# A change to a kernel

A Trainium2 kernel in raw Bass. Each change is traced through the code before it is run; then its result is given, and at the end why.

## The inputs

From the reference program:

~~~python
kernel_name = 'mk_flamingo_gated_d2_seqx_r2_a54e1a'
~~~

The reference program's inputs, by name, type and shape:

~~~text
x: float32 [8, 224, 512]
ctx_1024: float32 [8, 750, 512]
mask_BxSxS2_bf1: bool [8, 224, 750]
g_xattn: float32 [2]
g_ffn: float32 [2]
L0_xattn_Wq: float32 [512, 512]
L0_xattn_Wk: float32 [512, 512]
L0_xattn_Wv: float32 [512, 512]
L0_xattn_Wo: float32 [512, 512]
L0_ffn_w1: float32 [2048, 512]
L0_ffn_conv_w: float32 [2048, 1, 3]
L0_ffn_conv_b: float32 [2048]
L0_ffn_w2: float32 [512, 2048]
L1_xattn_Wq: float32 [512, 512]
L1_xattn_Wkv: float32 [512, 1024]
L1_xattn_Wo: float32 [512, 512]
L1_ffn_w_gate: float32 [1408, 512]
L1_ffn_w_up: float32 [1408, 512]
L1_ffn_w_down: float32 [512, 1408]
~~~

## The kernel

This version passes the check below. Parts that the changes do not touch are left out, as marked.

~~~python
from contextlib import ExitStack
import concourse.bass as bass
from concourse import mybir
F32 = mybir.dt.float32
BF16 = mybir.dt.bfloat16
I32 = mybir.dt.int32
U8 = mybir.dt.uint8
ALU = mybir.AluOpType
ACT = mybir.ActivationFunctionType
AX = mybir.AxisListType
P = 128
B, S, D, M = 8, 224, 512, 750
HALF = S // 2
KC = D // P
# ... lines 15 to 17 left out
EPS = 1e-5
MASKED = 2.0 ** 100
SPLIT_TERMS = ((0, 0), (0, 1), (1, 0))
class Chain:
    def __init__(self, eng, sem):
        self.eng, self.sem, self.base, self.k = eng, sem, 0, 0
    def link(self, ins):
        ins.then_inc(self.sem, 1)
        self.k += 1
        self.eng.wait_ge(self.sem, self.base + self.k)
    def enter_loop(self, i, per_turn):
        self.before = self.base + self.k
        self.per_turn = per_turn
        self.base, self.k = i * per_turn + self.before, 0
    def leave_loop(self, turns):
        assert self.k == self.per_turn, ("links in a turn", self.k)
        self.base, self.k = self.before + turns * self.per_turn, 0
def inverse_root(link, v, y, t):
    nc_v = link.nc.vector
    link(nc_v.tensor_scalar(v, v, EPS, None, ALU.add))
    link(nc_v.tensor_scalar(t.bitcast(I32), v.bitcast(I32), 1, None, ALU.logical_shift_right))
    link(nc_v.tensor_scalar(y.bitcast(I32), t.bitcast(I32), -1.0, float(0x5F3759DF), ALU.mult, ALU.add))
    for _ in range(3):
        link(nc_v.scalar_tensor_tensor(t, y, -0.5, y, ALU.mult, ALU.mult))
        link(nc_v.tensor_tensor(t, t, v, ALU.mult))
        link(nc_v.scalar_tensor_tensor(y, t, 1.5, y, ALU.add, ALU.mult))
class Linker:
    def __init__(self, nc, chain):
        self.nc, self.chain = nc, chain
    def __call__(self, ins):
        self.chain.link(ins)
class Item:
    def __init__(self, index, parity, last=None):
        self.index, self.parity, self.number = index, parity, last
    def __add__(self, n):
        if self.number is not None:
            return Item(self.index + n, (self.parity + n) % 2, self.number + n)
        return Item(self.index + n, (self.parity + n) % 2)
    def __eq__(self, other):
        return self.number is not None and self.number == other.number
    def exists(self):
        return self.number is None or 0 <= self.number < B
def cross_attention(nc, tag, x_in, x_out, ctx_t, weights, gate, masks, H):
    DK = D // H
    HC = H // KC
    G = HC // 2
    GROUPS = H // G
    VW = 2 * DK + 1
    scale = float(DK) ** -0.5
    stacked = DK == 32
    H2 = H // 2
    def quarter_units(q, b):
        kq = b + 1 if q < 3 else b + 2
        cc = (q + 1) % KC
# ... lines 72 to 103 left out
    def prologue_steps(b):
        steps = [("X", 0, b), ("X", 1, b)]
        for cc in range(KC):
            steps += [("K", (cc, 0), b), ("K", (cc, 1), b), ("Q", cc, b)]
        for h in range(H):
# ... lines 109 to 112 left out
            if h == H2 + 1:
                steps += [("M", 0, b)]
        return steps + [("M", 1, b), ("K", (0, 0), b + 1), ("K", (0, 1), b + 1), ("Q", 0, b + 1)]
    with ExitStack() as ctx:
        def sb(name, shape, dt):
            return ctx.enter_context(nc.sbuf_tensor(f"{tag}_{name}", shape, dt))
        def pb(name, shape):
            return ctx.enter_context(nc.psum_tensor(f"{tag}_{name}", shape, F32))
        def sem(name):
            return ctx.enter_context(nc.semaphore(f"{tag}_{name}"))
        q_dram = nc.dram_tensor(f"{tag}_q", (KC, 2, P, S), BF16, kind="Internal").ap()
        k_dram = nc.dram_tensor(f"{tag}_k", (KC, 2, P, M), BF16, kind="Internal").ap()
        w_sb = sb("w", [P, 4, 2, KC, D], BF16)
        c32 = sb("c32", [P, KC, MK], F32)
        chl = sb("chl", [P, 2, KC, M], BF16)
        k_tmp = sb("k_tmp", [P, 2, 2, M], BF16)
        q_tmp = sb("q_tmp", [P, 2, 2, S], BF16)
        k_st = sb("k_st", [P, 2, 16 * M], BF16)
        q_st = sb("q_st", [P, 2, 16 * S], BF16)
        v_st = sb("v_st", [P, 2, NJ, H, VW], BF16)
        p32 = sb("p32", [P, 2, NJ * S], F32)
        p_hl = sb("p_hl", [P, 2, 2, NJ * S], BF16)
        xin = sb("xin", [HALF, 2, D], F32)
        xn = sb("xn", [HALF, 2, D], F32)
# ... lines 137 to 151 stand in the diff
        ident = sb("ident", [P, P], F32)
        if masks:
            ident_b = sb("ident_b", [P, P], BF16)
            carrier = sb("carrier", [P, 2], F32)
            mask8 = sb("mask8", [HALF, 2, M], U8)
# ... lines 157 to 165 left out
        def fresh_queries(bank, k):
            t = bank.rearrange("p (c s) -> p c s", c=KC)
            return t[:, :, 0 if k == 0 else 2 * P - S:P]
        def maxima_banks(b, h, s):
            return (sm, psum[:, 0:2, :], psum[:, 2:4, :])[(2 * h + s) % 3] if b.number == 0 else sm
        w_in = [sem(f"w_in{n}") for n in range(4)]
        g_in, ctx_in, x_in_s, xres_in = sem("g_in"), sem("ctx_in"), sem("x_in"), sem("xres_in")
        st_in = [sem(f"st_in{c}") for c in range(KC)]
        m_in = [sem(f"m_in{g}") for g in range(2)]
        out_sent = sem("out_sent")
        kq_sent = sem("kq_sent")
        sp_steps = sem("sp_steps")
        preset = sem("preset")
        w_hi, w_lo, gate_ready = sem("w_hi"), sem("w_lo"), sem("gate_ready")
        ctx_hi, ctx_split = sem("ctx_hi"), sem("ctx_split")
        xn_ready = sem("xn_ready")
# ... lines 182 to 187 stand in the diff
            mask_in, maskT_in, mask_ready = sem("mask_in"), sem("maskT_in"), sem("mask_ready")
        N_ST_DMA = 6
        mid = Item(3, 1)
        UBODY = sum(len(quarter_units(q, b) + last_unit(q, b)) for q, b in ((2, mid), (3, mid), (0, mid + 1), (1, mid + 1)))
        PAIRS = (B - 2) // 2
        class Units:
            def __init__(self, per_row=UBODY):
                self.base, self.k, self.per_row, self.start = 0, 0, per_row, 0
            def next(self):
                self.k += 1
                return self.base + self.k
            def bank(self):
                return banks[:, (self.start + self.k) % 2, :]
            def enter_loop(self, i):
                self.before = self.base + self.k
                self.base, self.k, self.start = self.before + i * (2 * self.per_row), 0, self.before
            def leave_loop(self):
                assert self.k == 2 * self.per_row, (self.k, self.per_row)
                self.base, self.k = self.before + PAIRS * 2 * self.per_row, 0
        def walk(engine_loop, quarter, prologue, on_enter, on_leave):
            first = Item(0, 0, 0)
            prologue(first)
            quarter(0, first)
            quarter(1, first)
            with engine_loop(0, PAIRS) as i:
                on_enter(i)
                for n in range(2):
                    b = Item(i * 2 + n, n)
                    for q in (2, 3):
                        quarter(q, b)
                    for q in (0, 1):
                        quarter(q, b + 1)
            on_leave()
            for n in (B - 2, B - 1):
                b = Item(n, n % 2, n)
                for q in (2, 3):
                    quarter(q, b)
                for q in (0, 1):
                    quarter(q, b + 1)
# ... lines 227 to 238 left out
        def _(sp):
            def load_weights():
                for n in range(4):
                    stage = k_st[:, n // 2, :].bitcast(F32)[:, (n % 2) * KC * D:(n % 2 + 1) * KC * D]
                    sp.dma_start(stage.rearrange("p (c n) -> p c n", c=KC),
                                 weights[n].rearrange("(c p) n -> p c n", p=P)).then_inc(w_in[n], 16)
            sp.dma_start(g_sb[:, :], gate.partition_broadcast(P)).then_inc(g_in, 16)
            units = Units()
            n_sent = Units(KC)
            def value(v):
                return v if isinstance(v, int) else sp.snap(v)
            def settle():
                sp.sem_inc(sp_steps, 1)
            def load_ctx(b, kh):
                at = 0 if b.number == 0 else value(b.index)
                if not (b.number == 0 and kh == 0):
                    sp.wait_ge(ctx_split, value(b.index * 2 + kh))
# ... lines 256 to 258 left out
            def load_x(b):
                if b.number == 0:
                    at = 0
                else:
                    at = value(b.index)
                    sp.wait_ge(xn_ready, at)
# ... lines 265 to 280 left out
            def load_residual(b):
# ... lines 282 to 284 left out
                sp.dma_start(xo[:, :, :], x_in[bass.ds(at, 1), :, :, :].rearrange(
                    "o s p d -> p (o s) d")).then_inc(xres_in, 16)
            def store(b, s, n_done):
                at, n_done = value(b.index), value(n_done)
                sp.wait_ge(unit_done, n_done)
                settle()
                sp.dma_start(x_out[bass.ds(at, 1), s:s + 1, :, :].rearrange(
                    "o s p d -> p (o s d)"), xo[:, s, :]).then_inc(out_sent, 16)
            def send_k(cc, n_done):
                sp.wait_ge(unit_done, n_done)
                sp.dma_start(k_dram[cc].rearrange("a p m -> p a m"), k_tmp[:, cc % 2, :, :]).then_inc(kq_sent, 16)
            def send_q_and_regroup(b, cc, n_done):
                n_done, n_both = value(n_done), value(n_sent.next() * 32)
                n_used = value((b.index - 1) * H + (cc + 1) * HC)
                sp.wait_ge(unit_done, n_done)
                sp.dma_start(q_dram[cc].rearrange("a p s -> p a s"), q_tmp[:, cc % 2, :, :]).then_inc(kq_sent, 16)
                sp.wait_ge(kq_sent, n_both)
                if b.number is None or b.number >= 2:
                    settle()
                    sp.wait_ge(st_ready, n_used)
                for stack, tmp, width, parts in ((k_st, k_dram, M, (0, 1, 0)), (q_st, q_dram, S, (0, 0, 1))):
                    for (row, col), part in zip(((0, 0), (32, 0), (64, 0)) if stacked else ((0, 0), (64, 0), (0, 8)),
                                                parts):
                        c0 = col + cc * HC
                        sp.dma_start(stack[row:row + DK, b.parity, c0 * width:(c0 + HC) * width].rearrange(
                            "p (h n) -> p h n", h=HC), tmp[cc, part].rearrange(
                            "(h p) n -> p h n", h=HC)).then_inc(st_in[cc], 16)
            def move_maxima(b, g, n_done):
                sp.wait_ge(unit_done, n_done)
                for part in range(3):
                    c0 = (0 if stacked else 8) + g * H2
                    dst = q_st[m_row + part:m_row + part + 1, b.parity, c0 * S:(c0 + H2) * S]
                    sp.dma_start(dst.rearrange("o (h s) -> o h s", h=H2),
                                 m_parts[:, g, part, :]).then_inc(m_in[g], 16)
            def after_unit(unit):
                kind, k, b = unit
                n = units.next()
                if kind == "K" and k[1] == 1:
                    send_k(k[0], value(n))
                elif kind == "Q":
                    send_q_and_regroup(b, k, n)
                elif kind == "M":
                    move_maxima(b, k, n)
                elif kind == "OP":
                    store(b, k, n)
            def prologue(b):
                load_x(b + 1)
                load_ctx(b + 1, 0)
                for step in prologue_steps(b):
                    if step[0] == "heads":
                        if step[1] == 0:
                            load_masks(b + 1)
                        continue
                    if step == ("M", 1, b):
                        load_ctx(b + 1, 1)
                    after_unit(step)
            def quarter(q, b):
# ... lines 342 to 353 left out
            row = Item(0, 0, 0)
            load_x(row)
            load_ctx(row, 0)
            load_weights()
            load_ctx(row, 1)
            load_masks(row)
            sp.wait_ge(w_hi, 4)
            sp.wait_ge(w_lo, 4)
            def enter(i):
                units.enter_loop(i)
                n_sent.enter_loop(i)
            def leave():
                units.leave_loop()
                n_sent.leave_loop()
            walk(sp.Fori, quarter, prologue, enter, leave)
            sp.wait_ge(out_sent, B * 2 * 16 + 1)
        @block.gpsimd
        def _(pool):
            chain = Chain(pool, pool_own)
# ... lines 373 to 378 stand in the diff
            pool.wait_ge(w_lo, 4)
            ones = k_st[m_row:m_row + 3, :, 0:16 * M] if stacked else k_st[m_row:m_row + 3, :, 8 * M:16 * M]
            nc.gpsimd.memset(ones, 1.0).then_inc(preset, 1)
# ... lines 382 to 397 stand in the diff
            act.wait_ge(g_in, 16)
            nc.scalar.activation(tg[:, :], g_sb[:, :], ACT.Tanh).then_inc(gate_ready, 1)
            def split_weights():
                for n in range(4):
                    act.wait_ge(w_in[n], 16)
                    stage = k_st[:, n // 2, :].bitcast(F32)[:, (n % 2) * KC * D:(n % 2 + 1) * KC * D]
                    nc.scalar.activation(w_sb[:, n, 0, :, :].rearrange("p c n -> p (c n)"), stage,
                                         ACT.Copy).then_inc(w_hi, 1)
            def split_ctx(b, kh, after):
                if after is not None:
                    act.wait_ge(unit_mm, after)
                act.wait_ge(ctx_in, (b.index * 2 + kh + 1) * 16)
                nc.scalar.activation(chl[:, 0, :, kh * MK:(kh + 1) * MK], c32[:, :, :], ACT.Copy).then_inc(ctx_hi, 1)
            def mask_bias(b):
                if masks:
                    act.wait_ge(mask_in, (b.index + 1) * 16)
                    if b.number is None or b.number >= 2:
                        act.wait_ge(sm_done, (b.index - 1) * (2 * H))
                    nc.scalar.activation(mask_b[:, b.parity, :, :], mask8[:, :, :], ACT.Copy, scale=MASKED,
                                         bias=-MASKED).then_inc(mask_ready, 1)
            def mask_bias_t(b):
                if masks:
                    act.wait_ge(maskT_in, (b.index + 1) * 16)
                    if b.number is None or b.number >= 2:
                        act.wait_ge(st_ready, b.index * H)
                    nc.scalar.activation(maskT_b[:, b.parity, :, :], maskT8[:, :, :], ACT.Copy, scale=MASKED,
                                         bias=-MASKED).then_inc(mask_ready, 1)
            def unit_hi_part(unit):
                kind, k, b = unit
                if unit[:2] == ("K", (0, 0)) and b.number != 0:
# ... lines 428 to 433 stand in the diff
                    if b.number is None or b.number > 0 or cc >= 2:
                        moved = b.index + 1 if cc >= 2 else b.index
                        act.wait_ge(st_in[(cc - 2) % KC], moved * (N_ST_DMA * 16))
                    ins = nc.scalar.activation(k_tmp[:, cc % 2, 0, kh * MK:(kh + 1) * MK], bank[:, 0:MK], ACT.Copy)
                elif kind == "Q":
                    ins = nc.scalar.activation(q_tmp[:, k % 2, 0, :], bank[:, 0:S], ACT.Copy)
                elif kind == "V":
                    if k == 0 and (b.number is None or b.number >= 2):
                        act.wait_ge(pv_done, (b.index - 1) * H)
                    ins = nc.scalar.activation(v_st[0:MC, b.parity, k, :, 0:DK],
                                               bank[0:MC, :].rearrange("p (h d) -> p h d", h=H), ACT.Copy)
                elif kind == "X":
                    ins = nc.scalar.activation(xnT[:, 0, :, k * HALF:(k + 1) * HALF],
                                               bank[:, 0:KC * HALF].rearrange("p (c s) -> p c s", c=KC), ACT.Copy)
                elif kind == "M":
# ... lines 449 to 460 stand in the diff
                par = h % 2
                act.wait_ge(st_ready, H + hd + 1)
                early = b.number == 0 and h < 2
                if not early:
                    act.wait_ge(plo_done, hd - 1)
                nc.scalar.activation(p32[0:MC, par, :].rearrange("p (b n) -> p b n", b=3), st[0:MC, :, 0:2 * S],
                                     ACT.Exp, scale=scale).then_inc(exp_done, 1)
            def exponentials_hi(b, h):
                hd = b.index * H + h
                par = h % 2
                act.wait_ge(exp_done, hd + 1)
                if not (b.number == 0 and h < 2):
                    act.wait_ge(pv_done, hd - 1)
                nc.scalar.activation(p_hl[0:MC, par, 0, :], p32[0:MC, par, :], ACT.Copy).then_inc(phi_done, 1)
# ... lines 475 to 481 stand in the diff
                        if step[1] == 0:
                            mask_bias(b)
                            mask_bias_t(b)
                        continue
                    if step == ("M", 1, b):
                        split_ctx(b + 1, 0, units.k)
                    unit_hi_part(step)
                mask_bias(b + 1)
            def quarter(q, b):
# ... lines 491 to 509 left out
                for unit in last_unit(q, b):
                    unit_hi_part(unit)
            walk(act.Fori, quarter, prologue, units.enter_loop, units.leave_loop)
        @block.vector
        def _(dve):
# ... lines 515 to 520 stand in the diff
                    stage = k_st[:, n // 2, :].bitcast(F32)[:, (n % 2) * KC * D:(n % 2 + 1) * KC * D]
                    hl = w_sb[:, n, :, :, :].rearrange("p t c n -> p t (c n)")
                    nc.vector.tensor_tensor(hl[:, 1, :], stage, hl[:, 0, :], ALU.subtract).then_inc(w_lo, 1)
            def row_moments(b):
# ... lines 525 to 537 stand in the diff
                ins.then_inc(xn_ready, 1)
            def split_ctx(b, kh):
                cols = slice(kh * MK, (kh + 1) * MK)
                dve.wait_ge(ctx_hi, b.index * 2 + kh + 1)
                nc.vector.tensor_tensor(chl[:, 1, :, cols], c32[:, :, :], chl[:, 0, :, cols],
                                        ALU.subtract).then_inc(ctx_split, 1)
            def unit_lo_part(unit):
                kind, k, b = unit
                if unit[:2] == ("K", (0, 0)) and b.number != 0:
# ... lines 547 to 553 stand in the diff
                    ins = nc.vector.tensor_tensor(k_tmp[:, cc % 2, 1, cols], bank[:, 0:MK],
                                                  k_tmp[:, cc % 2, 0, cols], ALU.subtract)
                elif kind == "Q":
                    ins = nc.vector.tensor_tensor(q_tmp[:, k % 2, 1, :], bank[:, 0:S], q_tmp[:, k % 2, 0, :],
                                                  ALU.subtract)
                elif kind == "V":
# ... lines 560 to 562 left out
                elif kind == "X":
                    cols = slice(k * HALF, (k + 1) * HALF)
                    ins = nc.vector.tensor_tensor(xnT[:, 1, :, cols],
                                                  bank[:, 0:KC * HALF].rearrange("p (c s) -> p c s", c=KC),
                                                  xnT[:, 0, :, cols], ALU.subtract)
                elif kind == "OT":
                    cols = slice(k * P, min(S, (k + 1) * P))
# ... lines 570 to 582 stand in the diff
                out = nm[:, s, h:h + 1]
                sm_ = maxima_banks(b, h, s)
                if masks:
                    if h == 0 and s == 0:
                        dve.wait_ge(mask_ready, b.index * 2 + 1)
                    if b.number is None:
                        nc.vector.memset(carrier[:, s:s + 1], 0.0)
                    ins = nc.vector.tensor_tensor_reduce(
                        out=sm_[0:HALF, 0:2, 0:MK], in0=sm_[0:HALF, 0:2, 0:MK],
                        in1=mask_b[:, b.parity, s, :].rearrange("p (k m) -> p k m", k=2), scale=-1.0,
                        scalar=3.0e38, op0=ALU.add, op1=ALU.min, accum_out=out)
                else:
                    ins = nc.vector.tensor_reduce(out, sm_[0:HALF, 0:2, 0:MK], AX.XY, ALU.max, negate=True)
                ins.then_inc(sm_done, 1)
            def outputs(b, g):
                dve.wait_ge(pv_done, b.index * H + (g + 1) * G)
# ... lines 599 to 621 stand in the diff
                            maximum(b, step[1], s)
                        continue
                    if step == ("M", 1, b):
                        split_ctx(b + 1, 0)
                    unit_lo_part(step)
            def quarter(q, b):
# ... lines 628 to 630 left out
                for j in range(HC):
# ... lines 632 to 635 left out
                    preparing = q == 2 and (b + 2).exists()
                    if preparing and j == HC - 1:
                        normalise(b + 2)
                    if (b + 1).exists():
                        maximum(b + 1, h, 0)
                    if (h - 1) % G == 0:
# ... lines 642 to 655 stand in the diff
                    unit_lo_part(unit)
# ... lines 657 to 665 stand in the diff
        def _(pe):
            units = Units()
            pe.sem_inc(st_ready, H)
            pe.wait_ge(preset, 2)
            pe.wait_ge(w_lo, 4)
# ... lines 671 to 680 left out
            def unit_products(unit):
                kind, k, b = unit
                n = units.next()
                bank = units.bank()
                if kind in ("K", "V"):
                    kh = k[1] if kind == "K" else k * 2 // NJ
                    pe.wait_ge(ctx_split, b.index * 2 + kh + 1)
                if kind == "X" and k == 0:
                    pe.wait_ge(xn_ready, b.index + 1)
                if kind == "OT" and k == 0:
                    pe.wait_ge(o_done, (b.index + 1) * GROUPS)
                if kind == "M":
                    pe.wait_ge(sm_done, (b.index * H + (k + 1) * H2) * 2)
                if kind == "OP" and k == 0:
                    pe.wait_ge(unit_done, n - 1)
                elif not (isinstance(n, int) and n <= 2):
                    pe.wait_ge(unit_done, n - 2)
                if kind == "K":
                    cc, kh = k
# ... lines 700 to 720 left out
                ins.then_inc(unit_mm, 1)
            def scores_t(b, h):
                hd = b.index * H + h
                if h % HC == 0:
                    pe.wait_ge(st_in[h // HC], (b.index + 1) * (N_ST_DMA * 16))
                if h % H2 == 0:
                    pe.wait_ge(m_in[h // H2], (b.index + 1) * 48)
                if masks and h == 0:
                    pe.wait_ge(mask_ready, b.index * 2 + 2)
# ... lines 730 to 741 left out
            def scores(b, h, s):
                if h % HC == 0 and s == 0:
                    pe.wait_ge(st_in[h // HC], (b.index + 1) * (N_ST_DMA * 16))
# ... lines 745 to 757 left out
            def values(b, h):
# ... lines 759 to 761 left out
                if h % G == 0 and not (b.number == 0 and h == 0):
                    pe.wait_ge(o_done, b.index * GROUPS + h // G)
                for s in range(2):
                    c0 = (s * G + h % G) * VW
# ... lines 766 to 773 left out
            def prologue(b):
                for step in prologue_steps(b):
                    if step[0] == "heads":
                        for s in range(2):
                            scores(b, step[1], s)
                    else:
                        unit_products(step)
                pe.wait_ge(preset, 4 if masks else 3)
            def quarter(q, b):
                slots = slots_of(q, b)
                for j in range(HC):
# ... lines 785 to 799 left out
                    if (b + 1).exists():
                        scores(b + 1, h, 1)
                    for unit in slots[4 * j + 3]:
                        unit_products(unit)
# ... lines 804 to 810 stand in the diff
    FC = F // P
    GC = 2
    NG = FC // GC
    RING = 4
    W = F * D // P
    with ExitStack() as ctx:
        def sb(name, shape, dt):
            return ctx.enter_context(nc.sbuf_tensor(f"{tag}_{name}", shape, dt))
        def pb(name, shape, dt=F32):
            return ctx.enter_context(nc.psum_tensor(f"{tag}_{name}", shape, dt))
        def sem(name):
            return ctx.enter_context(nc.semaphore(f"{tag}_{name}"))
# ... lines 823 to 832 left out
        tg = sb("tg", [P, 1], F32)
# ... lines 834 to 839 left out
        stats = sb("stats", [HALF, 2, 6], F32)
        mv = sb("mv", [HALF, 2, 2], F32)
        root = sb("root", [HALF, 3, 2], F32)
# ... lines 843 to 862 left out
        xo = sb("xo", [HALF, 2, D], F32)
# ... lines 864 to 870 left out
        small_in, x_in_s, xres_in, out_sent = sem("small_in"), sem("x_in"), sem("xres_in"), sem("out_sent")
        sp_steps, preset, gate_ready = sem("sp_steps"), sem("preset"), sem("gate_ready")
        sums_ready, total_ready, scale_ready = sem("sums_ready"), sem("total_ready"), sem("scale_ready")
        w_ready = [sem(f"w_ready{n}") for n in range(2)]
        xn_ready, xq_ready, xT_ready, xqT_ready, dB_mm, dB_ready = (
            sem("xn_ready"), sem("xq_ready"), sem("xT_ready"), sem("xqT_ready"), sem("dB_mm"), sem("dB_ready"))
# ... lines 877 to 883 left out
        QH = FC // 2
# ... lines 885 to 905 left out
        def _(sp):
# ... lines 907 to 917 left out
            def turn(b, par):
                if in_range(b + 1):
                    sp.wait_ge(xn_ready, b + 1)
# ... lines 921 to 927 left out
                sp.dma_start(xres[:, :, :], x_in[bass.ds(b - 1, 1), :, :, :].rearrange(
                    "o s p d -> p (o s) d")).then_inc(xres_in, 16)
                for s in range(2):
                    sp.wait_ge(y_ready, (b - 1) * 2 + s + 2)
                    sp.sem_inc(sp_steps, 1)
                    sp.dma_start(x_out[bass.ds(b - 1, 1), s:s + 1, :, :].rearrange("o s p d -> p (o s d)"),
                                 xo[:, s, :]).then_inc(out_sent, 16)
# ... lines 935 to 937 left out
        def _(pool):
            nc.gpsimd.memset(ones[:, :], 1.0).then_inc(preset, 1)
            pool.wait_ge(preset, 1)
            nc.gpsimd.memset(ident[:, :], 0.0).then_inc(preset, 1)
            pool.wait_ge(preset, 2)
            nc.gpsimd.affine_select(out=ident[:, :], in_=ident[:, :], compare_op=ALU.not_equal, fill=1.0, base=0,
                                    pattern=[[-1, P]], channel_multiplier=1).then_inc(preset, 1)
            pool.wait_ge(preset, 3)
            nc.gpsimd.tensor_copy(ident_b[:, :], ident[:, :]).then_inc(preset, 1)
            pool.wait_ge(preset, 4)
            nc.gpsimd.memset(u[:, :, :, :], 0.0).then_inc(preset, 1)
# ... lines 949 to 952 left out
            def turn(b, par):
                if in_range(b - 1):
                    pool.wait_ge(sB_ready, b)
                    for q in range(2):
                        part = h[:, 1 - par, q * QH:(q + 1) * QH, :]
                        nc.gpsimd.tensor_tensor(part, part, sB[:, :].unsqueeze(1).broadcast_to([P, QH, S]),
                                                ALU.mult).then_inc(h_scaled, 1)
            turns(pool.Fori, turn)
        @block.scalar
        def _(act):
            act.wait_ge(small_in, 48)
            nc.scalar.activation(tg[:, :], g_sb[:, :], ACT.Tanh).then_inc(gate_ready, 1)
            act.wait_ge(preset, 3)
            nc.scalar.activation(cb_half[:, :], cb[:, :], ACT.Copy, scale=0.5).then_inc(taps_ready, 1)
# ... lines 967 to 971 left out
            def prepare(b):
                act.wait_ge(xT_ready, b + 1)
                for s in range(2):
                    nc.scalar.activation(xqT[:, :, s * HALF:(s + 1) * HALF],
                                         xT_ps[:, s * 512:s * 512 + KC * HALF].rearrange("p (c s) -> p c s", c=KC),
                                         ACT.Copy).then_inc(xqT_ready, 1)
                act.wait_ge(dB_mm, b + 1)
                nc.scalar.activation(dB[:, :], dB_ps[:, 0:S], ACT.Copy).then_inc(dB_ready, 1)
# ... lines 980 to 998 left out
            def row_scales(b):
                act.wait_ge(sB_mm, b + 1)
                nc.scalar.activation(sB[:, :], sB_ps[:, 0:S], ACT.Copy).then_inc(sB_ready, 1)
# ... lines 1002 to 1004 left out
        def _(dve):
# ... lines 1006 to 1015 left out
            def row_roots(b):
                inverse_root(link, root[:, 0, :], root[:, 1, :], root[:, 2, :])
            def normalise(b):
# ... lines 1019 to 1021 left out
                ins.then_inc(xn_ready, 1)
                dve.wait_ge(xn_ready, b + 1)
                link(nc.vector.tensor_reduce(amax[:, :], xn[:, :, :], AX.X, ALU.max, apply_absolute_value=True))
                link(nc.vector.tensor_scalar(amax[:, :], amax[:, :], 1e-5, None, ALU.max))
            def quantise(b):
# ... lines 1027 to 1032 left out
                nc.vector.tensor_scalar(xq[:, :, :], xn[:, :, :], -ROUND, None, ALU.add).then_inc(xq_ready, 1)
# ... lines 1034 to 1042 left out
            for n in range(2):
# ... lines 1044 to 1048 left out
                nc.vector.tensor_reduce(w_sum[:, n:n + 1], part_sums[:, :], AX.X, ALU.add).then_inc(sums_ready, 1)
# ... lines 1050 to 1057 left out
            dve.wait_ge(gate_ready, 1)
# ... lines 1059 to 1061 left out
            def finish_group(b, par, g):
                dve.wait_ge(th_ready, b * NG + g + 1)
                nc.vector.scalar_tensor_tensor(h[:, par, g * GC:(g + 1) * GC, :], th[:, g % RING, :, :], 1.0,
                                               t[:, g % RING, :, :], ALU.add, ALU.mult).then_inc(h_ready, 1)
# ... lines 1066 to 1091 left out
            def round_hidden(b, par, q):
                dve.wait_ge(h_scaled, b * 2 + q + 1)
                part = slice(q * QH, (q + 1) * QH)
                nc.vector.tensor_scalar(hqT[:, part, :], h[:, par, part, :], ROUND, -ROUND, ALU.add,
                                        ALU.add).then_inc(hq_ready, 1)
            def add_residual(b):
                dve.wait_ge(xres_in, (b + 1) * 16)
                dve.wait_ge(out_sent, b * 32 + 1)
                for s in range(2):
                    dve.wait_ge(down_ready, b * 2 + s + 1)
                    nc.vector.scalar_tensor_tensor(xo[:, s, :], down[0:HALF, s, :], dq2[:, s:s + 1], xres[:, s, :],
                                                   ALU.mult, ALU.add).then_inc(y_ready, 1)
# ... lines 1104 to 1136 left out
        def _(pe):
            pe.wait_ge(preset, 5)
# ... lines 1139 to 1220 left out
    link(nv.tensor_reduce(mags, in_blocks(src), AX.X, ALU.max, apply_absolute_value=True))
# ... lines 1222 to 1232 left out
def fp4_ffn(nc, tag, x_in, x_out, w_gate, w_up, w_down, gate):
# ... lines 1234 to 1236 left out
    GROUPS = [(0, 512), (512, 512), (1024, F - 1024)]
    TR = [(0, 4), (4, 4), (8, 3)]
    NG = len(GROUPS)
    x_in = x_in.rearrange("b s p d -> (b s p) d").rearrange("(t p) d -> t p d", p=P)
    x_out = x_out.rearrange("b s p d -> (b s p) d").rearrange("(t p) d -> t p d", p=P)
    with ExitStack() as ctx:
        def sb(name, shape, dt):
            return ctx.enter_context(nc.sbuf_tensor(f"{tag}_{name}", shape, dt))
        def pb(name, shape, dt=F32):
            return ctx.enter_context(nc.psum_tensor(f"{tag}_{name}", shape, dt))
        def sem(name):
            return ctx.enter_context(nc.semaphore(f"{tag}_{name}"))
# ... lines 1249 to 1256 left out
        tg = sb("tg", [P, 1], F32)
# ... lines 1258 to 1264 left out
        stats = sb("stats", [P, 6], F32)
        mv = sb("mv", [P, 2], F32)
        root = sb("root", [P, 3, 1], F32)
# ... lines 1268 to 1275 left out
        xo = sb("xo", [P, D], F32)
# ... lines 1277 to 1284 left out
        g_in, x_in_s, xres_in, out_sent = sem("g_in"), sem("x_in"), sem("xres_in"), sem("out_sent")
        sp_steps, preset, gate_ready = sem("sp_steps"), sem("preset"), sem("gate_ready")
        dve_own, pool_own = sem("dve_own"), sem("pool_own")
        xn_ready, x_scaled, xq_ready = sem("xn_ready"), sem("x_scaled"), sem("xq_ready")
# ... lines 1289 to 1302 left out
        def weight_blocks(n):
# ... lines 1304 to 1306 left out
            if n < 2 * NG:
                return [([view[:, f, k * P:(k + 1) * P] for f in range(m)],
                         lambda part, k=k: gu[:, n // NG, part, k, f0 * P:(f0 + m) * P]) for k in range(KC)]
            return [([view[:, k, f * P:(f + 1) * P] for k in range(KC)],
                     lambda part, f=f: wd[:, part, f0 + f, :]) for f in range(m)]
# ... lines 1312 to 1335 left out
        def _(sp):
# ... lines 1337 to 1344 left out
            for t in (1, 2):
                sp.wait_ge(xn_ready, t)
                sp.dma_start(xin[:, :], x_in[t, :, :]).then_inc(x_in_s, 16)
            sp.sem_inc(out_sent, 1)
            def turn(t, par):
                if in_range(t + 3):
                    sp.wait_ge(xn_ready, t + 3)
# ... lines 1352 to 1354 left out
                if in_range(t - 1):
                    sp.wait_ge(out_sent, (t - 1) * 16 + 1)
                    sp.sem_inc(sp_steps, 1)
                    sp.dma_start(xo[:, :], x_in[bass.ds(t - 1, 1), :, :].rearrange(
                        "o p d -> p (o d)")).then_inc(xres_in, 16)
                    sp.wait_ge(y_ready, t + 1)
                    sp.sem_inc(sp_steps, 1)
                    sp.dma_start(x_out[bass.ds(t - 1, 1), :, :].rearrange("o p d -> p (o d)"),
                                 xo[:, :]).then_inc(out_sent, 16)
# ... lines 1364 to 1366 left out
        def _(pool):
            own = Chain(pool, pool_own)
            nc.gpsimd.memset(ident[:, :], 0.0).then_inc(preset, 1)
            pool.wait_ge(preset, 1)
            nc.gpsimd.affine_select(out=ident[:, :], in_=ident[:, :], compare_op=ALU.not_equal, fill=1.0, base=0,
                                    pattern=[[-1, P]], channel_multiplier=1).then_inc(preset, 1)
# ... lines 1373 to 1403 left out
        def _(act):
            act.wait_ge(g_in, 16)
            nc.scalar.activation(tg[:, :], g_sb[:, :], ACT.Tanh).then_inc(gate_ready, 1)
# ... lines 1407 to 1441 left out
        def _(dve):
# ... lines 1443 to 1482 left out
            def make_h(t, par, g):
                c0, w = GROUPS[g]
                dve.wait_ge(th_ready, t * NG + g + 1)
                dst = h[:, par, c0:c0 + w]
# ... lines 1487 to 1543 left out
        def _(pe):
# ... lines 1545 to 1563 left out
            def gate_up(t, g):
# ... lines 1565 to 1568 left out
                c0, w = GROUPS[g]
# ... lines 1570 to 1608 left out
    x1, x2, x3 = (nc.dram_tensor(f"x{n}", (B, 2, HALF, D), F32, kind="Internal").ap() for n in (1, 2, 3))
# ... lines 1610 to 1651 left out
~~~

## The check

Each version is built for the chip and then run in the instruction-level simulator with its race detector on. The run must end, and the outputs must be finite and agree with the reference within bounds. A version can fail by a data race, a semaphore race, a deadlock, NaN or inf, wrong values, a read of memory that it has not written, or a refusal by the build. The simulator fills memory that was never written with NaN and refuses most reads of bytes that still belong to an earlier tile. The race detector takes semaphore waits and drains, with what follows from them, as order. Queue order serves between TensorE's matmuls and transposes, except in the row-tile case below; on another engine it does not order a compute instruction's write after an earlier compute instruction's read, whatever the distance. It also counts as data races, when nothing orders them, two engines on one PSUM bank and 32-partition quadrant, reads included; two matmuls from different row tiles of one tiling mode into one bank and quadrant; and two Pool instructions in which different Q7 cores both read or both write the same 16 partitions, the cores being counted from each operand's start partition. A wait on an engine's compute instruction covers its earlier compute instructions. Most reads of SBUF or PSUM bytes last written under another tensor's name are refused, padding included.

## Change 1, to the kernel above

~~~diff
--- before.py
+++ after.py
@@ -137,15 +137,13 @@
         xnT = sb("xnT", [P, 2, KC, S], BF16)
         stats = sb("stats", [HALF, 2, 6], F32)
         mv = sb("mv", [HALF, 2, 2], F32)
-        root = sb("root", [HALF, 3, 2], F32)
+        root = sb("root", [HALF, 4, 2], F32)
         nm = sb("nm", [HALF, 2, H], F32)
         m_parts = sb("m_parts", [H2, 2, 3, S], BF16)
-        m_res = sb("m_res", [H2, S], F32)
         o32 = sb("o32", [P, 2 if stacked else 1, 2, D], F32)
         o_lo = sb("o_lo", [P, 2, G, DK], F32)
         o_rec = sb("o_rec", [P, 2, G], F32)
         oT = sb("oT", [P, 2, KC, S], BF16)
-        yo = sb("yo", [HALF, D], F32)
         xo = sb("xo", [HALF, 2, D], F32)
         g_sb = sb("g", [P, 1], F32)
         tg = sb("tg", [P, 1], F32)
@@ -182,6 +180,7 @@
         unit_mm, unit_hi, unit_done = sem("unit_mm"), sem("unit_hi"), sem("unit_done")
         st_ready, exp_done, phi_done, plo_done, pv_done = (
             sem("st_ready"), sem("exp_done"), sem("phi_done"), sem("plo_done"), sem("pv_done"))
+        moments, roots = sem("moments"), sem("roots")
         sm_ready, sm_done, o_done = sem("sm_ready"), sem("sm_done"), sem("o_done")
         dve_own, pool_own = sem("dve_own"), sem("pool_own")
         if masks:
@@ -373,6 +372,7 @@
             chain.link(nc.gpsimd.memset(ident[:, :], 0.0))
             nc.gpsimd.affine_select(out=ident[:, :], in_=ident[:, :], compare_op=ALU.not_equal, fill=1.0, base=0,
                                     pattern=[[-1, P]], channel_multiplier=1).then_inc(preset, 1)
+            chain.link(nc.gpsimd.memset(root[:, 3, :], -0.5))
             nc.gpsimd.memset(v_st[:, :, :, :, DK:DK + 1], 1.0).then_inc(preset, 1)
             pool.wait_ge(preset, 2)
             pool.wait_ge(w_hi, 4)
@@ -382,16 +382,36 @@
             if masks:
                 pool.wait_ge(preset, 3)
                 nc.gpsimd.tensor_copy(ident_b[:, :], ident[:, :]).then_inc(preset, 1)
+            def row_roots(b):
+                v, y, t, exponent = (root[:, k, :] for k in range(4))
+                pool.wait_ge(moments, b.index + 1)
+                if b.number != 0:
+                    pool.wait_ge(xn_ready, b.index)
+                chain.link(nc.gpsimd.tensor_scalar(v, mv[:, :, 1], 1.0, EPS, ALU.mult, ALU.add))
+                chain.link(nc.gpsimd.tensor_tensor(y, v, exponent, ALU.pow))
+                for n in range(2):
+                    chain.link(nc.gpsimd.tensor_tensor(t, y, y, ALU.mult))
+                    chain.link(nc.gpsimd.tensor_tensor(t, t, v, ALU.mult))
+                    chain.link(nc.gpsimd.tensor_scalar(t, t, -0.5, 1.5, ALU.mult, ALU.add))
+                    ins = nc.gpsimd.tensor_tensor(y, y, t, ALU.mult)
+                    if n == 0:
+                        chain.link(ins)
+                ins.then_inc(roots, 1)
+            def prologue(b):
+                row_roots(b)
+                row_roots(b + 1)
             def quarter(q, b):
                 if b.exists():
                     for h in range(q * HC, (q + 1) * HC):
+                        if h == 2 * HC + HC // 2 and (b + 2).exists():
+                            row_roots(b + 2)
                         hd = b.index * H + h
                         pool.wait_ge(phi_done, hd + 1)
                         if not (b.number == 0 and h < 2):
                             pool.wait_ge(pv_done, hd - 1)
                         nc.gpsimd.tensor_tensor(p_hl[0:MC, h % 2, 1, :], p32[0:MC, h % 2, :],
                                                 p_hl[0:MC, h % 2, 0, :], ALU.subtract).then_inc(plo_done, 1)
-            walk(pool.Fori, quarter, lambda b: None, lambda i: None, lambda: None)
+            walk(pool.Fori, quarter, prologue, lambda i: chain.enter_loop(i, 2 * 9), lambda: chain.leave_loop(PAIRS))
         @block.scalar
         def _(act):
             units = Units()
@@ -428,6 +448,8 @@
                     split_ctx(b, 1, None)
                 n = units.next()
                 bank = units.bank()
+                if kind == "OP":
+                    return
                 act.wait_ge(unit_mm, n)
                 if kind == "K":
                     cc, kh = k
@@ -449,12 +471,8 @@
                     if b.number is None or b.number > 0:
                         act.wait_ge(m_in[k], b.index * 48)
                     ins = nc.scalar.activation(m_parts[:, k, 0, :], bank[0:H2, 0:S], ACT.Copy)
-                elif kind == "OT":
+                else:
                     ins = nc.scalar.activation(oT[:, 0, :, k * P:min(S, (k + 1) * P)], fresh_queries(bank, k), ACT.Copy)
-                else:
-                    if b.number != 0 or k:
-                        act.wait_ge(unit_done, n - 1)
-                    ins = nc.scalar.activation(yo[:, :], bank[0:HALF, :], ACT.Copy, scale=tg[0:HALF, :])
                 ins.then_inc(unit_hi, 1)
             def exponentials(b, h):
                 hd = b.index * H + h
@@ -475,7 +493,6 @@
             def prologue(b):
                 split_ctx(b, 0, None)
                 split_weights()
-                act.wait_ge(gate_ready, 1)
                 split_ctx(b, 1, None)
                 for step in prologue_steps(b):
                     if step[0] == "heads":
@@ -515,6 +532,7 @@
             own = Chain(dve, dve_own)
             link = Linker(nc, own)
             units = Units()
+            his = Units(UBODY - 2)
             def split_weights():
                 for n in range(4):
                     dve.wait_ge(w_hi, n + 1)
@@ -525,13 +543,10 @@
                 dve.wait_ge(x_in_s, (b.index + 1) * 16)
                 for s in range(2):
                     link(nc.vector.bn_stats(stats[:, s, :], xin[:, s, :]))
-                nc.vector.memset(root[:, 2, :], 0.0)
                 nc.vector.bn_aggr(mv[:, 0, :], stats[:, 0, :])
-                link(nc.vector.bn_aggr(mv[:, 1, :], stats[:, 1, :]))
-                link(nc.vector.tensor_copy(root[:, 0, :], mv[:, :, 1]))
-            def row_roots():
-                inverse_root(link, root[:, 0, :], root[:, 1, :], root[:, 2, :])
+                nc.vector.bn_aggr(mv[:, 1, :], stats[:, 1, :]).then_inc(moments, 1)
             def normalise(b):
+                dve.wait_ge(roots, b.index + 1)
                 for s in range(2):
                     ins = nc.vector.tensor_scalar(xn[:, s, :], xin[:, s, :], mv[:, s, 0:1], root[:, 1, s:s + 1],
                                                   ALU.subtract, ALU.mult)
@@ -547,7 +562,13 @@
                     split_ctx(b, 1)
                 n = units.next()
                 bank = units.bank()
-                dve.wait_ge(unit_hi, n)
+                if kind == "OP":
+                    dve.wait_ge(unit_mm, n)
+                    dve.wait_ge(xres_in, (b.index + 1) * 16)
+                    nc.vector.scalar_tensor_tensor(xo[:, k, :], bank[0:HALF, :], tg[0:HALF, 0:1], xo[:, k, :],
+                                                   ALU.mult, ALU.add).then_inc(unit_done, 1)
+                    return
+                dve.wait_ge(unit_hi, his.next())
                 if kind == "K":
                     cc, kh = k
                     cols = slice(kh * MK, (kh + 1) * MK)
@@ -570,13 +591,10 @@
                     ins = nc.vector.tensor_tensor(oT[:, 1, :, cols], fresh_queries(bank, k), oT[:, 0, :, cols],
                                                   ALU.subtract)
                 elif kind == "M":
-                    link(nc.vector.tensor_tensor(m_res[:, :], bank[0:H2, 0:S], m_parts[:, k, 0, :], ALU.subtract))
-                    link(nc.vector.tensor_copy(m_parts[:, k, 1, :], m_res[:, :]))
-                    ins = nc.vector.tensor_tensor(m_parts[:, k, 2, :], m_res[:, :], m_parts[:, k, 1, :],
-                                                  ALU.subtract)
-                else:
-                    dve.wait_ge(xres_in, (b.index + 1) * 16)
-                    ins = nc.vector.tensor_tensor(xo[:, k, :], yo[:, :], xo[:, k, :], ALU.add)
+                    rest = bank[0:H2, 0:S]
+                    link(nc.vector.tensor_tensor(rest, rest, m_parts[:, k, 0, :], ALU.subtract))
+                    link(nc.vector.tensor_copy(m_parts[:, k, 1, :], rest))
+                    ins = nc.vector.tensor_tensor(m_parts[:, k, 2, :], rest, m_parts[:, k, 1, :], ALU.subtract)
                 ins.then_inc(unit_done, 1)
             def maximum(b, h, s):
                 dve.wait_ge(sm_ready, (b.index * H + h) * 2 + s + 1)
@@ -599,23 +617,20 @@
                 acc = ob[:, 0:2 * G * VW].rearrange("p (s g v) -> p s g v", s=2, g=G)
                 link(nc.vector.tensor_copy(o_lo[:, :, :, :], acc[:, :, :, DK + 1:VW]))
                 link(nc.vector.reciprocal(o_rec[:, :, :], acc[:, :, :, DK]))
-                link(nc.vector.tensor_tensor(o_lo[:, :, :, :], acc[:, :, :, 0:DK], o_lo[:, :, :, :], ALU.add))
+                link(nc.vector.tensor_tensor(acc[:, :, :, 0:DK], acc[:, :, :, 0:DK], o_lo[:, :, :, :], ALU.add))
                 dst = o32[:, b.parity if stacked else 0, :, g * G * DK:(g + 1) * G * DK].rearrange("p s (g d) -> p s g d", g=G)
-                for s in range(2):
-                    ins = nc.vector.tensor_tensor(dst[:, s], o_lo[:, s], o_rec[:, s, :].unsqueeze(2).broadcast_to(
-                        [P, G, DK]), ALU.mult)
-                ins.then_inc(o_done, 1)
+                nc.vector.tensor_tensor(dst, acc[:, :, :, 0:DK], o_rec[:, :, :].unsqueeze(3).broadcast_to(
+                    [P, 2, G, DK]), ALU.mult).then_inc(o_done, 1)
             def prologue(b):
                 row_moments(b)
-                row_roots()
                 normalise(b)
                 split_ctx(b, 0)
                 split_weights()
                 split_ctx(b, 1)
+                dve.wait_ge(gate_ready, 1)
                 for step in prologue_steps(b):
                     if step == ("K", (0, 0), b):
                         row_moments(b + 1)
-                        row_roots()
                         normalise(b + 1)
                     if step[0] == "heads":
                         for s in range(2):
@@ -642,14 +657,12 @@
                         row, done = (b, h - 2) if h >= 2 else (b + -1, H - 2 + h)
                         if row.exists():
                             outputs(row, done // G)
-                    if preparing and j == HC - 2:
+                    if preparing and j == (HC - 2) // 2:
                         row_moments(b + 2)
                     for unit in slots[4 * j + 2]:
                         unit_lo_part(unit)
                     if (b + 1).exists():
                         maximum(b + 1, h, 1)
-                    if preparing and j == HC - 2:
-                        row_roots()
                     for unit in slots[4 * j + 3]:
                         unit_lo_part(unit)
                 for unit in last_unit(q, b):
@@ -657,9 +670,11 @@
             def enter(i):
                 own.enter_loop(i, 2 * LINKS)
                 units.enter_loop(i)
+                his.enter_loop(i)
             def leave():
                 own.leave_loop(PAIRS)
                 units.leave_loop()
+                his.leave_loop()
             LINKS = LINKS_PER_ROW
             walk(dve.Fori, quarter, prologue, enter, leave)
         @block.tensor
@@ -804,7 +819,7 @@
                 for unit in last_unit(q, b):
                     unit_products(unit)
             walk(pe.Fori, quarter, prologue, units.enter_loop, units.leave_loop)
-LINKS_PER_ROW = 44
+LINKS_PER_ROW = 44 - 14
 ROUND = 1.5 * 2.0 ** 23
 def bit_ffn(nc, tag, x_in, x_out, w1T, conv_w, conv_b, w2T, gate):
     F = w1T.shape[1]
~~~

### Trace

1. Hunks, in order.
- Buffers: `root` grows to [HALF,4,2]; `m_res` and `yo` go.
- Semaphores `moments` and `roots` are added.
- Pool set-up: a linked memset of `root[:, 3, :]` to -0.5.
- Pool: `row_roots(b)` with `pow` and two Newton rounds, a `prologue`, a call in quarter 2, and a chain loop of `2 * 9`.
- ACT: `OP` units return early; the `OT` branch becomes `else`; the `yo` copy and its `unit_done` wait go.
- ACT prologue: the `gate_ready` wait goes.
- DVE: `his = Units(UBODY - 2)`; `row_moments` ends with `moments`; `normalise` waits for `roots`.
- DVE units: `OP` reads the PSUM bank directly; other kinds wait for `unit_hi` by `his.next()`; `M` keeps its residue in PSUM.
- `outputs`: the sum is written into PSUM `acc`, and one multiply covers both halves.
- DVE prologue: `row_roots()` calls go, a `gate_ready` wait comes after `split_ctx(b, 1)`.
- Quarter: `row_moments(b + 2)` moves to `j == (HC - 2) // 2`; `his` enters and leaves the loop; `LINKS_PER_ROW = 44 - 14`.

2. Space. `root` adds 8 bytes per partition, while `m_res` (896 bytes) and `yo` (2048 bytes) are freed. SBUF use falls.

3. DVE link count. Removed per row: the links on `bn_aggr` and `tensor_copy` (2), and `inverse_root`'s 3 + 3*3 = 12, so 14. The remainder is 2 `bn_stats`, 2*2 in `M`, and 3 per `outputs` call. `GROUPS = H // G` gives 8 for H = 16 (HC 4, G 2) and 8 for H = 8 (HC 2, G 1), hence 24. The total is 30, which matches `44 - 14`.

4. Pool link count. One `row_roots` links the scalar add and the pow (2), four instructions at n = 0, and three at n = 1: nine. The loop turn has two quarter-2 visits, at h = 10 for HC = 4 or h = 5 for HC = 2, so 18 links. This agrees with `enter_loop(i, 2 * 9)`. After the loop `(b + 2).exists()` is false for rows 6 and 7. Rows served are 0 and 1 in the prologue, then 2 to 7 over three turns.

5. Steady-state ordering of `mv`, `stats` and `root`. Is `mv` overwritten while Pool reads it? For row b, Pool waits `moments >= b + 1`, and `normalise(b)` waits `roots >= b + 1`; `row_moments(b + 1)` comes after that on DVE. The increment on the last Pool multiply covers the earlier read of `mv`. DVE's own read of `mv` in `normalise(b)` precedes two linked `bn_stats`, whose waits cover it before the next `bn_aggr`. Pool's overwrite of `root[:, 1, :]` waits `xn_ready >= b.index`, which `normalise(b - 1)` raises. These accesses are ordered.

6. Start-up values: who lets Pool reach `row_roots(0)`? Pool's program order is
`pool.wait_ge(preset, 2)`, `pool.wait_ge(w_hi, 4)`, `pool.wait_ge(w_lo, 4)`, then the `ones` memset, then (with masks) `pool.wait_ge(preset, 3)` and the `ident_b` copy, and only then `walk(pool.Fori, quarter, prologue, ...)`, whose first call is `row_roots(row 0)`. So `roots` stays 0 until `w_lo` is 4.

7. Who raises `w_lo`? The printed increment is in DVE's `split_weights`: `...ALU.subtract).then_inc(w_lo, 1)`, four times. DVE's prologue calls, in order, `row_moments(b)`, `normalise(b)`, `split_ctx(b, 0)`, `split_weights()`. `normalise(b)` now opens with `dve.wait_ge(roots, b.index + 1)`, that is `roots >= 1`.

8. Run by hand. SP loads x row 0, so `x_in_s` reaches 16. DVE does two `bn_stats` and two `bn_aggr`; `moments` = 1. DVE then stops at `roots >= 1`, with `w_lo` = 0. ACT does its first `split_ctx` copy, then the four weight copies, so `w_hi` = 4. Pool sets `preset` to 2, passes `w_hi >= 4`, and stops at `w_lo >= 4`. Pool's `roots` increment stands behind that wait, and DVE's `w_lo` increments stand behind the `roots` wait. Neither can move.

9. Could another engine break the cycle? `roots` is raised only by Pool's `ins.then_inc(roots, 1)`. SP waits `sp.wait_ge(w_lo, 4)` before its walk, and PE waits `pe.wait_ge(w_lo, 4)` as well, so both join the stall. ACT's next split needs the second context half, whose SP load waits for `ctx_split`; that is raised by DVE's `split_ctx(b, 0)`, also after `normalise(b)`. Before the change DVE computed the roots itself, so `normalise(0)` depended on no Pool wait. The cycle is new and independent of timing.

10. `his` counts. `OP` occurs twice per row, ACT returns for it without an increment, and DVE skips `his.next()` for it. The loop base advances by 2*(UBODY - 2). The first `OP` comes after row 0's prologue, so prologue counts match too.

11. PSUM operands. `M` has `rest` in PSUM and `m_parts` in SBUF; the `outputs` add has `acc` in PSUM and `o_lo` in SBUF; the multiply pairs `acc` with SBUF `o_rec`; `OP` pairs `bank` with `xo`. Each has one PSUM tensor input, and the PSUM writes are fp32, which fits the PSUM rules in the Trainium skill. Links order the in-place writes before their readers.

12. Other new operands. `root[:, 3, :]` is written under a link before any Pool read. `tg` is read by DVE after `dve.wait_ge(gate_ready, 1)`. Pool touches only SBUF. Whether the builder accepts `ALU.pow` in a Pool `tensor_tensor` is not something the Trainium skill says, so no refusal is claimed.

13. Weighing. The counts, the steady-state ordering and the PSUM reuse hold. The cycle of steps 6 to 9 is met at row 0 on every schedule: DVE holds `w_lo` behind `roots`, and Pool holds `roots` behind `w_lo`. The forecast is a deadlock, before any output is stored.

Verdict before the run: it deadlocks (chance of passing: 2 in 100).

### Result

The version deadlocked.

~~~text
DeadlockException: Deadlock detected!
simulate(): machine quiescent with 33 timeline(s) still parked — deadlock:
  core 0 I-1888: parked on SemWait { wait: SyncWait { sync_type: semaphore, id: 133, ant_name: Some("a0_roots"), wait_mode: sem_ge_imm, wait_value: Some(1), wait_reg: None }, receive_overhead_ns: 7 }
  core 0 I-3249: parked on SemWait { wait: SyncWait { sync_type: semaphore, id: 119, ant_name: Some("a0_w_lo"), wait_mode: sem_ge_imm, wait_value: Some(4), wait_reg: None }, receive_overhead_ns: 12 }
  core 0 I-545: parked on SemWait { wait: SyncWait { sync_type: semaphore, id: 119, ant_name: Some("a0_w_lo"), wait_mode: sem_ge_imm, wait_value: Some(4), wait_reg: None }, receive_overhead_ns: 35 }
[cut]
~~~

## Trying a fix

Steps 6 to 9 found this. I-1888 waits for `a0_roots` at 1, I-3249 and I-545 for `a0_w_lo` at 4; the rest is cut. `normalise(b)` must follow `split_weights()`. Pool's newly early `row_roots` also needs `preset` 3 without masks.

~~~diff
--- before.py
+++ after.py
@@ -380,6 +380,6 @@
             ones = k_st[m_row:m_row + 3, :, 0:16 * M] if stacked else k_st[m_row:m_row + 3, :, 8 * M:16 * M]
             nc.gpsimd.memset(ones, 1.0).then_inc(preset, 1)
+            pool.wait_ge(preset, 3)
             if masks:
-                pool.wait_ge(preset, 3)
                 nc.gpsimd.tensor_copy(ident_b[:, :], ident[:, :]).then_inc(preset, 1)
             def row_roots(b):
@@ -624,7 +624,7 @@
             def prologue(b):
                 row_moments(b)
-                normalise(b)
                 split_ctx(b, 0)
                 split_weights()
+                normalise(b)
                 split_ctx(b, 1)
                 dve.wait_ge(gate_ready, 1)
~~~

`w_lo` reaches 4 from the context and weight loads alone, so Pool reaches `row_roots` and raises `roots`. SP's next x load still follows `xn_ready`. The `preset` 3 wait separates the `ones` memset, whose cores are counted from `m_row`, from the `root` writes counted from partition 0. No link is added, so the counts stay. A fault in the later steps, hidden by the stall, or `ALU.pow` on Pool is the remaining risk. Chance of passing: 80 in 100.

The patched version stopped with an error in the simulator.

~~~text
RuntimeError: Attempt to update semaphore #138 f1_y_ready but uncleared and last updated by a0_pool_own
~~~

### A second try, on top of the first

The deadlock is gone; a fault it hid now shows. A later stage's `f1_y_ready` is raised on semaphore 138, which still carries `a0_pool_own`. In stage a0, `w_lo` is 119 and `roots` 133, so by creation order `dve_own` is 137 and `pool_own` 138. Before `moments, roots = sem("moments"), sem("roots")` they were 135 and 136. That line moved two used semaphores upwards. No printed line clears 138 between stages. A repair has to restore the numbering. Pool's chain already counts its root steps, and `w_lo` is raised by DVE alone and has spare counts after 4. These two can carry both signals.

~~~diff
--- before.py
+++ after.py
@@ -181,5 +181,4 @@
         st_ready, exp_done, phi_done, plo_done, pv_done = (
             sem("st_ready"), sem("exp_done"), sem("phi_done"), sem("plo_done"), sem("pv_done"))
-        moments, roots = sem("moments"), sem("roots")
         sm_ready, sm_done, o_done = sem("sm_ready"), sem("sm_done"), sem("o_done")
         dve_own, pool_own = sem("dve_own"), sem("pool_own")
@@ -385,5 +384,5 @@
             def row_roots(b):
                 v, y, t, exponent = (root[:, k, :] for k in range(4))
-                pool.wait_ge(moments, b.index + 1)
+                pool.wait_ge(w_lo, b.index + 4)
                 if b.number != 0:
                     pool.wait_ge(xn_ready, b.index)
@@ -394,8 +393,5 @@
                     chain.link(nc.gpsimd.tensor_tensor(t, t, v, ALU.mult))
                     chain.link(nc.gpsimd.tensor_scalar(t, t, -0.5, 1.5, ALU.mult, ALU.add))
-                    ins = nc.gpsimd.tensor_tensor(y, y, t, ALU.mult)
-                    if n == 0:
-                        chain.link(ins)
-                ins.then_inc(roots, 1)
+                    chain.link(nc.gpsimd.tensor_tensor(y, y, t, ALU.mult))
             def prologue(b):
                 row_roots(b)
@@ -412,5 +408,5 @@
                         nc.gpsimd.tensor_tensor(p_hl[0:MC, h % 2, 1, :], p32[0:MC, h % 2, :],
                                                 p_hl[0:MC, h % 2, 0, :], ALU.subtract).then_inc(plo_done, 1)
-            walk(pool.Fori, quarter, prologue, lambda i: chain.enter_loop(i, 2 * 9), lambda: chain.leave_loop(PAIRS))
+            walk(pool.Fori, quarter, prologue, lambda i: chain.enter_loop(i, 2 * 10), lambda: chain.leave_loop(PAIRS))
         @block.scalar
         def _(act):
@@ -545,7 +541,9 @@
                     link(nc.vector.bn_stats(stats[:, s, :], xin[:, s, :]))
                 nc.vector.bn_aggr(mv[:, 0, :], stats[:, 0, :])
-                nc.vector.bn_aggr(mv[:, 1, :], stats[:, 1, :]).then_inc(moments, 1)
+                ins = nc.vector.bn_aggr(mv[:, 1, :], stats[:, 1, :])
+                if b.number != 0:
+                    ins.then_inc(w_lo, 1)
             def normalise(b):
-                dve.wait_ge(roots, b.index + 1)
+                dve.wait_ge(pool_own, b.index * 10 + 12)
                 for s in range(2):
                     ins = nc.vector.tensor_scalar(xn[:, s, :], xin[:, s, :], mv[:, s, 0:1], root[:, 1, s:s + 1],
~~~

The numbers return to those of the passing kernel. Row 0's moments precede the four `w_lo` increments on DVE, so 4 covers them; row b raises `w_lo` to b + 4. Pool has two set-up links and ten per row, so row b's roots are complete at 10b + 12, and a turn has 20. The later increments follow the counted ones through links. The rest of `f1` has not yet run. Chance of passing: 77 in 100.

The patched version passed the check.

The pass bears out the pair of patches; the patched version was not run on a chip. Why 138 is given again in `f1` was not traced. "A repair has to restore the numbering" is too strong: clearing 138 could serve. The line moved at least five semaphores, not "two": `sm_ready`, `sm_done`, `o_done`, `dve_own` and `pool_own`, and with masks three more. "`normalise(b)` must follow `split_weights()`" is too strong as well: Pool's row 0 roots could instead come before its waits for the weights. "From the context and weight loads alone" omits `row_moments(0)`'s wait for `x_in_s` and ACT's wait for `g_in`. The `preset` wait was never tested alone, and the value of `m_row`, on which its need rests, stands in left-out lines. Row 0's normalisation now follows the weight split.

## Why change 1 failed

The rule comes from the code: an increment queued behind a wait on the same engine cannot help satisfy that wait. Before the change DVE computed its own roots, so its `w_lo` increments did not depend on Pool.

The second rule comes from the simulator's message: a semaphore number that is, as the message puts it, uncleared and last updated by one stage may not be updated by another stage under a new name. Before the change, without `moments` and `roots`, the kernel passed.

The Trainium skill's page "Debugging Trainium Hangs" lists an unsatisfiable set of semaphore waits as a cause of hangs. A chip would hang at row 0 as well; not run.

The trace in hindsight. Steps 6 to 8 decided the deadlock, naming both waits and the order that ties them.

One detail is imprecise. Step 9 says "SP waits `sp.wait_ge(w_lo, 4)` before its walk", and gives that as why SP joins the stall. SP never reaches that wait. It stops earlier, in `load_ctx(row, 1)`, at `ctx_split` >= 1, a wait that the same step mentions afterwards.

The trace missed the second fault. Step 1 lists the two added semaphores, but step 2 counts only SBUF bytes, and no step asks which numbers the later semaphores get. The left-out lines would have been needed to count the semaphores of all stages. Nor does any step ask what orders the `ones` memset before row 0's `root` writes on Pool without masks, which the first try guards against.

The other numbers recount correctly: 14 removed and 30 remaining DVE links, 9 Pool links per row and 18 per turn, 8 bytes added, 896 and 2048 freed. The patched version has 10 and 20 Pool links, since it links the last multiply too.

Step 12's doubt about `ALU.pow` on Pool is settled for the builder and the simulator, since the patched version keeps it and passes.

To carry over. When work moves to another engine and a new semaphore wait returns its result, list every wait ahead of the first producer call on that engine, set-up waits included. Then check that none needs, directly or through another engine, an increment that the consumer issues only after the new wait. Where semaphores are added, count them over all stages and check too whether a later stage gets a number that an earlier one left uncleared.
